# A change to a kernel

A Trainium2 kernel in Tile for eight cores. Each change is traced through the code before it is run; then its result is given, and at the end why.

## The kernel

This version passes the check below.

~~~python
import concourse.bass as bass
import concourse.tile as tile
from concourse import mybir
from concourse.replica_groups import get_cc_xor_peer_info
F32 = mybir.dt.float32
BF = mybir.dt.bfloat16
ALU = mybir.AluOpType
ACT = mybir.ActivationFunctionType
AX = mybir.AxisListType
ALL = ("core_a", "core_b", "hbm")
def input_shard_spec():
    return {"x": (ALL, None, None), "adj": (ALL, None, None)}
def kernel(tc, ins, outs):
    nc = tc.nc
    out = outs[0]
    x, adj = ins["x"], ins["adj"]
    v, s, g, pe = nc.vector, nc.scalar, nc.gpsimd, nc.tensor
    with (
        tc.tile_pool(name="const", bufs=1) as cp,
        tc.tile_pool(name="work", bufs=2) as wp,
        tc.tile_pool(name="small", bufs=2) as sp,
        tc.psum_pool(name="ps", bufs=8) as pp,
    ):
        def bank(shape, dt=F32):
            return pp.tile(shape, dt, tag="b", name="b")
        xs, adjs = [], []
        for n in range(2):
            xs.append(cp.tile([128, 4, 256], BF, name=f"x{n}"))
            adjs.append(cp.tile([128, 4, 512], BF, name=f"adj{n}"))
        w1 = cp.tile([128, 4, 256], BF, name="w1")
        w2 = cp.tile([128, 2, 512], BF, name="w2")
        ew = cp.tile([128, 2, 4, 256], BF, name="ew")
        ow = cp.tile([128, 2, 256], BF, name="ow")
        rw = cp.tile([128, 2, 4], BF, name="rw")
        b1c = cp.tile([128, 4], BF, name="b1c")
        ebc = cp.tile([128, 4, 2], BF, name="ebc")
        gam = cp.tile([128, 512], BF, name="gam")
        bet = cp.tile([128, 512], BF, name="bet")
        b2b = cp.tile([128, 256], BF, name="b2b")
        rbb = cp.tile([128, 4], BF, name="rbb")
        obb = cp.tile([128, 256], BF, name="obb")
        nwb = cp.tile([128, 256], BF, name="nwb")
        def row(name):
            t = ins[name]
            return t[:].rearrange("(o f) -> o f", o=1).partition_broadcast(128)
        g.dma_start(out=xs[0][:], in_=x[0].rearrange("(p j) d -> p j d", j=4))
        for j in range(4):
            nc.sync.dma_start(
                out=adjs[0][:, j, :], in_=adj[0].rearrange("(p j) d -> p j d", j=4)[:, j, :]
            )
        nc.sync.dma_start(out=w1[:], in_=ins["L0_gnn_W1"][:, :].rearrange("(a p) d -> p a d", p=128))
        nc.sync.dma_start(out=w2[:], in_=ins["L0_gnn_W2"][:, :].rearrange("(a p) d -> p a d", p=128))
        ident = cp.tile([128, 128], BF, name="ident")
        v.memset(ident[:], 0.0)
        g.affine_select(
            out=ident[:], in_=ident[:], compare_op=ALU.not_equal, fill=1.0, base=0,
            pattern=[[-1, 128]], channel_multiplier=1,
        )
        onec = cp.tile([128, 1], BF, name="onec")
        v.memset(onec[:], 1.0)
        mhalf = cp.tile([128, 4], F32, name="mhalf")
        v.memset(mhalf[:], -0.5)
        wins0 = cp.tile([128, 4], F32, name="wins0")
        for e in range(4):
            v.memset(wins0[:, e:e + 1], float(e))
        g.dma_start(out=gam[:], in_=row("L0_gnn_gamma"))
        g.dma_start(out=bet[:], in_=row("L0_gnn_beta"))
        nc.sync.dma_start(out=b1c[:], in_=ins["L0_gnn_b1"][:].rearrange("(a p) -> p a", p=128))
        nc.sync.dma_start(out=xs[1][:], in_=x[1].rearrange("(p j) d -> p j d", j=4))
        nc.sync.dma_start(out=adjs[1][:], in_=adj[1].rearrange("(p j) d -> p j d", j=4))
        g.dma_start(out=b2b[:], in_=row("L0_gnn_b2"))
        nc.sync.dma_start(out=rw[:], in_=ins["L0_ffn_router_w"][:, :].rearrange("(a p) e -> p a e", p=128))
        for e in range(4):
            nc.sync.dma_start(out=ew[:, :, e, :], in_=ins["L0_ffn_expert_w"][e].rearrange("(a p) h -> p a h", p=128))
        nc.sync.dma_start(out=ebc[:], in_=ins["L0_ffn_expert_b"][:, :].rearrange("e (a p) -> p e a", p=128))
        nc.sync.dma_start(out=ow[:], in_=ins["L0_ffn_out_w"][:, :].rearrange("(a p) h -> p a h", p=128))
        g.dma_start(out=rbb[:], in_=row("L0_ffn_router_b"))
        g.dma_start(out=obb[:], in_=row("L0_ffn_out_b"))
        g.dma_start(out=nwb[:], in_=row("L0_ffn_norm_w"))
        def rsqrt(dst, src, scale, eps):
            w = dst.shape[-1]
            t = sp.tile([128, w], F32, name="rsq_t")
            g.tensor_scalar(out=t[:], in0=src, scalar1=scale, scalar2=eps, op0=ALU.mult, op1=ALU.add)
            g.tensor_tensor(out=dst, in0=t[:], in1=mhalf[:, :w], op=ALU.pow)
        def layernorm(src, dst, tag):
            st = sp.tile([128, 4, 6], F32, name=f"st_{tag}")
            mv = sp.tile([128, 4, 2], F32, name=f"mv_{tag}")
            rs = sp.tile([128, 4], F32, name=f"rs_{tag}")
            for j in range(4):
                v.bn_stats(out=st[:, j, :], in_=src[:, j, :])
                v.bn_aggr(out=mv[:, j, :], in_=st[:, j, :])
            rsqrt(rs[:], mv[:, :, 1], 1.0, 1e-5)
            for j in range(4):
                v.tensor_scalar(
                    out=dst[:, j, :], in0=src[:, j, :], scalar1=mv[:, j, 0:1], scalar2=rs[:, j:j + 1],
                    op0=ALU.subtract, op1=ALU.mult,
                )
        HT, HB, Gm, dn, dnb, xln, xb = [], [], [], [], [], [], []
        def prep(n):
            ht = wp.tile([128, 4, 512], BF, name="ht")
            hb = wp.tile([128, 4, 512], BF, name="hb")
            cnt = sp.tile([128, 4], F32, name="cnt")
            be = sp.tile([128, 4], F32, name="be")
            wc = sp.tile([128, 4], BF, name="wc")
            for kk in range(2):
                tp = bank([128, 2, 512], BF)
                for k2 in range(2):
                    k = 2 * kk + k2
                    for j in range(4):
                        pe.transpose(
                            out=tp[:, k2, j * 128:(j + 1) * 128],
                            in_=adjs[n][:, j, k * 128:(k + 1) * 128], identity=ident[:],
                        )
                s.copy(out=wc[:, 2 * kk:2 * kk + 2], in_=tp[:, :, 0])
                for k2 in range(2):
                    k = 2 * kk + k2
                    v.tensor_scalar(
                        out=ht[:, k, :], in0=tp[:, k2, :], scalar1=0.0, scalar2=0.0,
                        op0=ALU.not_equal, op1=ALU.add, accum_out=cnt[:, k:k + 1],
                    )
            v.tensor_scalar(out=be[:], in0=cnt[:], scalar1=1.0, scalar2=None, op0=ALU.max)
            v.reciprocal(out=be[:], in_=be[:])
            for k in range(4):
                v.tensor_scalar(out=hb[:, k, :], in0=ht[:, k, :], scalar1=be[:, k:k + 1], scalar2=None, op0=ALU.mult)
            dps = bank([128, 4])
            for j in range(4):
                for k in range(4):
                    pe.matmul(dps[:, j:j + 1], lhsT=ht[:, k, j * 128:(j + 1) * 128], rhs=wc[:, k:k + 1],
                              start=(k == 0), stop=(k == 3))
            d0 = sp.tile([128, 4], F32, name="d0")
            v.tensor_scalar(out=d0[:], in0=dps[:], scalar1=1.2e-38, scalar2=None, op0=ALU.max)
            v.reciprocal(out=d0[:], in_=d0[:])
            dnc = sp.tile([128, 4], F32, name="dnc")
            v.scalar_tensor_tensor(out=dnc[:], in0=dps[:], scalar=0.0, in1=d0[:], op0=ALU.is_gt, op1=ALU.mult)
            dnh = sp.tile([128, 4], BF, name="dnh")
            v.tensor_copy(out=dnh[:], in_=dnc[:])
            dbp = bank([128, 512])
            for j in range(4):
                pe.matmul(dbp[:, j * 128:(j + 1) * 128], lhsT=dnh[:, j:j + 1].to_broadcast([128, 128]), rhs=ident[:],
                          start=True, stop=True)
            db = wp.tile([128, 512], BF, name="db")
            s.copy(out=db[:], in_=dbp[:])
            gs = wp.tile([128, 4, 512], BF, name="gs")
            for i in range(4):
                gp = bank([128, 512 - 128 * i])
                for k in range(4):
                    pe.matmul(gp[:], lhsT=ht[:, k, i * 128:(i + 1) * 128], rhs=hb[:, k, i * 128:512],
                              start=(k == 0), stop=(k == 3))
                if i % 2 == 0:
                    s.copy(out=gs[:, i, i * 128:512], in_=gp[:])
                else:
                    v.tensor_copy(out=gs[:, i, i * 128:512], in_=gp[:])
            lp = bank([128, 6, 128], BF)
            o = 0
            for i in range(1, 4):
                o0 = o
                for j in range(i):
                    pe.transpose(out=lp[:, o, :], in_=gs[:, j, i * 128:(i + 1) * 128], identity=ident[:])
                    o += 1
                v.tensor_copy(out=gs[:, i, 0:i * 128], in_=lp[:, o0:o, :].rearrange("p a b -> p (a b)"))
            HT.append(ht); Gm.append(gs); dn.append(dnc); dnb.append(db)
        def ln1(n):
            xl = wp.tile([128, 4, 256], BF, name="xln")
            layernorm(xs[n], xl, "a")
            xbt = wp.tile([128, 4, 256], BF, name="xb")
            for j in range(4):
                g.tensor_tensor(out=xbt[:, j, :], in0=xs[n][:, j, :], in1=b2b[:], op=ALU.add)
            g.tensor_tensor(out=xbt[:], in0=xbt[:], in1=xl[:], op=ALU.add)
            xln.append(xl); xb.append(xbt)
        w1t = cp.tile([128, 2, 512], BF, name="w1t")
        w2t = cp.tile([128, 4, 256], BF, name="w2t")
        bWb = cp.tile([128, 256], F32, name="bWb")
        def weights():
            tp = bank([128, 2, 512], BF)
            for d in range(2):
                for a in range(4):
                    pe.transpose(out=tp[:, d, a * 128:(a + 1) * 128], in_=w1[:, a, d * 128:(d + 1) * 128],
                                 identity=ident[:])
            s.copy(out=w1t[:], in_=tp[:])
            w2g = cp.tile([128, 2, 512], F32, name="w2g")
            w2b = cp.tile([128, 2, 512], BF, name="w2b")
            sm = cp.tile([128, 2], F32, name="w2sum")
            bw = cp.tile([128, 2], F32, name="w2bw")
            w2c = cp.tile([128, 2, 512], BF, name="w2c")
            for a in range(2):
                v.scalar_tensor_tensor(out=w2g[:, a, :], in0=w2[:, a, :], scalar=1.0, in1=gam[:], op0=ALU.mult,
                                       op1=ALU.mult, accum_out=sm[:, a:a + 1])
                v.scalar_tensor_tensor(out=w2b[:, a, :], in0=w2[:, a, :], scalar=1.0, in1=bet[:], op0=ALU.mult,
                                       op1=ALU.mult, accum_out=bw[:, a:a + 1])
            v.tensor_scalar(out=sm[:], in0=sm[:], scalar1=1.0 / 512, scalar2=None, op0=ALU.mult)
            for a in range(2):
                v.tensor_scalar(out=w2c[:, a, :], in0=w2g[:, a, :], scalar1=sm[:, a:a + 1], scalar2=None,
                                op0=ALU.subtract)
            bwh = cp.tile([128, 2], BF, name="w2bwh")
            v.tensor_copy(out=bwh[:], in_=bw[:])
            tp2 = bank([128, 4, 256], BF)
            for h in range(4):
                for a in range(2):
                    pe.transpose(out=tp2[:, h, a * 128:(a + 1) * 128], in_=w2c[:, a, h * 128:(h + 1) * 128],
                                 identity=ident[:])
            s.copy(out=w2t[:], in_=tp2[:])
            bp = bank([128, 256])
            for a in range(2):
                pe.matmul(bp[:, a * 128:(a + 1) * 128], lhsT=bwh[:, a:a + 1].to_broadcast([128, 128]), rhs=ident[:],
                          start=True, stop=True)
            s.copy(out=bWb[:], in_=bp[:])
        x2s, xfs, xfo, ress = [], [], [], []
        def gnn(n):
            gs, xl = Gm[n], xln[n]
            tt = wp.tile([128, 2, 512], BF, name="tt")
            for d in range(2):
                tps = bank([128, 512])
                for k in range(4):
                    pe.matmul(tps[:], lhsT=xl[:, k, d * 128:(d + 1) * 128], rhs=gs[:, k, :],
                              start=(k == 0), stop=(k == 3))
                v.tensor_tensor(out=tt[:, d, :], in0=tps[:], in1=dnb[n][:], op=ALU.mult)
            rt = wp.tile([128, 4, 512], BF, name="rt")
            sq = wp.tile([128, 4, 512], BF, name="sq")
            for h in range(4):
                zp = bank([128, 512])
                for d in range(2):
                    pe.matmul(zp[:], lhsT=w1t[:, d, h * 128:(h + 1) * 128], rhs=tt[:, d, :],
                              start=(d == 0), stop=(d == 1))
                s.activation(out=rt[:, h, :], in_=zp[:], func=ACT.Relu, bias=b1c[:, h:h + 1])
                v.tensor_tensor(out=sq[:, h, :], in0=rt[:, h, :], in1=rt[:, h, :], op=ALU.mult)
            stp = bank([128, 8])
            for j in range(4):
                for h in range(4):
                    pe.matmul(stp[:, j:j + 1], lhsT=rt[:, h, j * 128:(j + 1) * 128], rhs=onec[:],
                              start=(h == 0), stop=(h == 3))
                for h in range(4):
                    pe.matmul(stp[:, 4 + j:5 + j], lhsT=sq[:, h, j * 128:(j + 1) * 128], rhs=onec[:],
                              start=(h == 0), stop=(h == 3))
            mu = sp.tile([128, 8], F32, name="mu")
            v.tensor_scalar(out=mu[:], in0=stp[:], scalar1=1.0 / 512, scalar2=None, op0=ALU.mult)
            m2 = sp.tile([128, 4], F32, name="m2")
            v.tensor_tensor(out=m2[:], in0=mu[:, 0:4], in1=mu[:, 0:4], op=ALU.mult)
            v.tensor_tensor(out=m2[:], in0=mu[:, 4:8], in1=m2[:], op=ALU.subtract)
            v.tensor_scalar(out=m2[:], in0=m2[:], scalar1=0.0, scalar2=None, op0=ALU.max)
            rs = sp.tile([128, 4], F32, name="rsg")
            rsqrt(rs[:], m2[:], 1.0, 1e-5)
            y0 = wp.tile([128, 4, 256], BF, name="y0")
            for jj in range(2):
                yp = bank([128, 2, 256])
                for j2 in range(2):
                    j = 2 * jj + j2
                    for h in range(4):
                        pe.matmul(yp[:, j2, :], lhsT=rt[:, h, j * 128:(j + 1) * 128], rhs=w2t[:, h, :],
                                  start=(h == 0), stop=(h == 3))
                for j2 in range(2):
                    j = 2 * jj + j2
                    v.scalar_tensor_tensor(out=y0[:, j, :], in0=yp[:, j2, :], scalar=rs[:, j:j + 1], in1=bWb[:],
                                           op0=ALU.mult, op1=ALU.add)
            x2 = wp.tile([128, 4, 256], BF, name="x2")
            for jj in range(2):
                op_ = bank([128, 2, 256])
                for j2 in range(2):
                    j = 2 * jj + j2
                    for k in range(4):
                        pe.matmul(op_[:, j2, :], lhsT=gs[:, k, j * 128:(j + 1) * 128], rhs=y0[:, k, :],
                                  start=(k == 0), stop=(k == 3))
                for j2 in range(2):
                    j = 2 * jj + j2
                    v.scalar_tensor_tensor(out=x2[:, j, :], in0=op_[:, j2, :], scalar=dn[n][:, j:j + 1],
                                           in1=xb[n][:, j, :], op0=ALU.mult, op1=ALU.add)
            x2s.append(x2)
        def ffn(n):
            x2 = x2s[n]
            xf = wp.tile([128, 4, 256], BF, name="xf")
            layernorm(x2, xf, "b")
            xo = wp.tile([128, 4, 256], BF, name="xo")
            for j in range(4):
                g.tensor_tensor(out=xo[:, j, :], in0=xf[:, j, :], in1=obb[:], op=ALU.add)
            tp = bank([128, 2, 512], BF)
            for j in range(4):
                for d in range(2):
                    pe.transpose(out=tp[:, d, j * 128:(j + 1) * 128], in_=xf[:, j, d * 128:(d + 1) * 128],
                                 identity=ident[:])
            xt = wp.tile([128, 2, 512], BF, name="xt")
            s.copy(out=xt[:], in_=tp[:])
            lp = bank([128, 4, 4])
            for j in range(4):
                for d in range(2):
                    pe.matmul(lp[:, j, :], lhsT=xt[:, d, j * 128:(j + 1) * 128], rhs=rw[:, d, :],
                              start=(d == 0), stop=(d == 1))
            L = sp.tile([128, 4, 4], F32, name="L")
            v.tensor_tensor(out=L[:], in0=lp[:], in1=rbb[:].unsqueeze(1).to_broadcast([128, 4, 4]), op=ALU.add)
            w = sp.tile([128, 4, 4], F32, name="wins")
            first = True
            for sh in range(1, 4):
                c = 4 - sh
                gt = sp.tile([128, 4, c], F32, name=f"gt{sh}")
                v.tensor_tensor(out=gt[:], in0=L[:, :, 0:c], in1=L[:, :, sh:4], op=ALU.is_ge)
                if first:
                    base = wins0[:].unsqueeze(1)
                    v.tensor_tensor(out=w[:, :, 0:c], in0=gt[:], in1=base[:, :, 0:c].to_broadcast([128, 4, c]), op=ALU.add)
                    v.memset(w[:, :, 3:4], 3.0)
                    first = False
                else:
                    v.tensor_tensor(out=w[:, :, 0:c], in0=w[:, :, 0:c], in1=gt[:], op=ALU.add)
                v.tensor_tensor(out=w[:, :, sh:4], in0=w[:, :, sh:4], in1=gt[:], op=ALU.subtract)
            sel = sp.tile([128, 4, 4], F32, name="sel")
            v.tensor_scalar(out=sel[:], in0=w[:], scalar1=1.5, scalar2=None, op0=ALU.is_ge)
            sl = sp.tile([128, 4, 4], F32, name="sl")
            v.tensor_tensor(out=sl[:], in0=sel[:], in1=L[:], op=ALU.mult)
            S = sp.tile([128, 4], F32, name="S")
            v.tensor_reduce(out=S[:], in_=sl[:], axis=AX.X, op=ALU.add)
            th = sp.tile([128, 4, 4], F32, name="th")
            v.scalar_tensor_tensor(out=th[:], in0=S[:].unsqueeze(2).to_broadcast([128, 4, 4]), scalar=-0.5, in1=L[:],
                                   op0=ALU.mult, op1=ALU.add)
            s.activation(out=th[:], in_=th[:], func=ACT.Tanh)
            v.tensor_scalar(out=th[:], in0=th[:], scalar1=0.5, scalar2=0.5, op0=ALU.mult, op1=ALU.add)
            mk = sp.tile([128, 4, 4], BF, name="mk")
            v.tensor_tensor(out=mk[:], in0=th[:], in1=sel[:], op=ALU.mult)
            cb = wp.tile([128, 2, 512], BF, name="cb")
            for e in range(4):
                mp = bank([128, 512])
                for j in range(4):
                    pe.matmul(mp[:, j * 128:(j + 1) * 128], lhsT=mk[:, j, e:e + 1].to_broadcast([128, 128]),
                              rhs=ident[:], start=True, stop=True)
                mb = wp.tile([128, 512], BF, name="mb")
                s.copy(out=mb[:], in_=mp[:])
                ht = wp.tile([128, 2, 512], BF, name="hte")
                for hh in range(2):
                    ep = bank([128, 512])
                    for d in range(2):
                        pe.matmul(ep[:], lhsT=ew[:, d, e, hh * 128:(hh + 1) * 128], rhs=xt[:, d, :],
                                  start=(d == 0), stop=(d == 1))
                    s.activation(out=ht[:, hh, :], in_=ep[:], func=ACT.Silu, bias=ebc[:, e, hh:hh + 1])
                mbb = mb[:].unsqueeze(1).to_broadcast([128, 2, 512])
                if e == 0:
                    v.tensor_tensor(out=cb[:], in0=ht[:], in1=mbb, op=ALU.mult)
                else:
                    v.tensor_tensor(out=ht[:], in0=ht[:], in1=mbb, op=ALU.mult)
                    v.tensor_tensor(out=cb[:], in0=cb[:], in1=ht[:], op=ALU.add)
            res = wp.tile([128, 4, 256], BF, name="res")
            y = wp.tile([128, 4, 256], BF, name="y")
            ys = wp.tile([128, 4, 256], BF, name="ys")
            yn = wp.tile([128, 4, 256], BF, name="yn")
            ss = sp.tile([128, 4], F32, name="ss")
            ri = sp.tile([128, 4], F32, name="ri")
            for j in range(4):
                fp = bank([128, 256])
                for hh in range(2):
                    pe.matmul(fp[:], lhsT=cb[:, hh, j * 128:(j + 1) * 128], rhs=ow[:, hh, :],
                              start=(hh == 0), stop=(hh == 1))
                v.tensor_tensor(out=y[:, j, :], in0=fp[:], in1=xo[:, j, :], op=ALU.add)
                s.activation(out=ys[:, j, :], in_=y[:, j, :], func=ACT.Square, accum_out=ss[:, j:j + 1])
                g.tensor_tensor(out=yn[:, j, :], in0=y[:, j, :], in1=nwb[:], op=ALU.mult)
            rsqrt(ri[:], ss[:], 1.0 / 256, 1e-6)
            for j in range(4):
                v.scalar_tensor_tensor(out=res[:, j, :], in0=yn[:, j, :], scalar=ri[:, j:j + 1], in1=x2[:, j, :],
                                       op0=ALU.mult, op1=ALU.add)
            ress.append(res)
        recv = cp.tile([128, 7, 2, 1024], BF, name="recv")
        prep(0)
        ln1(0)
        weights()
        gnn(0)
        prep(1)
        ln1(1)
        ffn(0)
        gnn(1)
        ffn(1)
        Pool, SP = mybir.EngineType.Pool, mybir.EngineType.SP
        with tc.collective(replica_groups=[list(range(8))], shared_outs=[recv[:]], sems=2) as cc:
            for n in range(2):
                for arm in tc.SwitchCoreId([Pool, SP], n=512):
                    r = arm.logical % 8
                    if r == 0:
                        nc.sync.dma_start(out=out[n].rearrange("(p j) d -> p (j d)", j=4), in_=ress[n][:].rearrange("p j d -> p (j d)"))
                        inc = 0
                        for q in range(1, 8):
                            inc += get_cc_xor_peer_info(arm.logical % 128 + q, q, node_id_4=arm.node_id_4).peer_dma_mask.bit_count()
                        cc.wait_entry_barrier(synchronizes=[recv[:]])
                        cc.wait_inc(cc.sems[n], inc, acquire=[recv[:, :, n, :]])
                        for q in range(1, 8):
                            nc.sync.dma_start(out=out[2 * q + n].rearrange("(p j) d -> p (j d)", j=4), in_=recv[:, q - 1, n, :])
                    else:
                        info = get_cc_xor_peer_info(arm.logical % 128, r, node_id_4=arm.node_id_4)
                        cc.remote_dma(
                            recv[:, r - 1, n, :], ress[n][:].rearrange("p j d -> p (j d)"), remote_sem=cc.sems[n],
                            pid=info.peer_pid, routing_id=info.peer_routing_id, dma_engine_mask=info.peer_dma_mask,
                        )
~~~

## The check

Each version is built for the chip and then run in the instruction-level simulator with its race detector on. The run must end, and the outputs must be finite and agree with the reference within bounds. A version can fail by a data race, a semaphore race, a deadlock, NaN or inf, wrong values, a read of memory that it has not written, or a refusal by the build. The simulator fills memory that was never written with NaN and refuses most reads of bytes that still belong to an earlier tile. Tile gives a tile its slot at its first write; tiles of one tag take their slots in the order in which the code first writes them, while other ready work may be reordered; a deadlock over slots is found when the kernel is built.

## Change 1, to the kernel above

~~~diff
--- before.py
+++ after.py
@@ -43,15 +43,29 @@
         def row(name):
             t = ins[name]
             return t[:].rearrange("(o f) -> o f", o=1).partition_broadcast(128)
-        g.dma_start(out=xs[0][:], in_=x[0].rearrange("(p j) d -> p j d", j=4))
-        for j in range(4):
-            nc.sync.dma_start(
-                out=adjs[0][:, j, :], in_=adj[0].rearrange("(p j) d -> p j d", j=4)[:, j, :]
-            )
+        s.preload_act_table_set("silu_and_others")
+        adj0 = adj[0].rearrange("(p j) d -> p j d", j=4)
+        nc.sync.dma_start(out=xs[0][:], in_=x[0].rearrange("(p j) d -> p j d", j=4))
+        for jj in range(2):
+            nc.sync.dma_start(out=adjs[0][:, 2 * jj:2 * jj + 2, :], in_=adj0[:, 2 * jj:2 * jj + 2, :])
         nc.sync.dma_start(out=w1[:], in_=ins["L0_gnn_W1"][:, :].rearrange("(a p) d -> p a d", p=128))
+        nc.sync.dma_start(out=xs[1][:], in_=x[1].rearrange("(p j) d -> p j d", j=4))
+        nc.sync.dma_start(out=adjs[1][:], in_=adj[1].rearrange("(p j) d -> p j d", j=4))
         nc.sync.dma_start(out=w2[:], in_=ins["L0_gnn_W2"][:, :].rearrange("(a p) d -> p a d", p=128))
+        nc.sync.dma_start(out=b1c[:], in_=ins["L0_gnn_b1"][:].rearrange("(a p) -> p a", p=128))
+        nc.sync.dma_start(out=gam[:], in_=row("L0_gnn_gamma"))
+        nc.sync.dma_start(out=bet[:], in_=row("L0_gnn_beta"))
+        nc.sync.dma_start(out=b2b[:], in_=row("L0_gnn_b2"))
+        nc.sync.dma_start(out=rw[:], in_=ins["L0_ffn_router_w"][:, :].rearrange("(a p) e -> p a e", p=128))
+        nc.sync.dma_start(out=rbb[:], in_=row("L0_ffn_router_b"))
+        nc.sync.dma_start(out=ebc[:], in_=ins["L0_ffn_expert_b"][:, :].rearrange("e (a p) -> p e a", p=128))
+        for e in range(4):
+            nc.sync.dma_start(out=ew[:, :, e, :], in_=ins["L0_ffn_expert_w"][e].rearrange("(a p) h -> p a h", p=128))
+        nc.sync.dma_start(out=ow[:], in_=ins["L0_ffn_out_w"][:, :].rearrange("(a p) h -> p a h", p=128))
+        nc.sync.dma_start(out=obb[:], in_=row("L0_ffn_out_b"))
+        nc.sync.dma_start(out=nwb[:], in_=row("L0_ffn_norm_w"))
         ident = cp.tile([128, 128], BF, name="ident")
-        v.memset(ident[:], 0.0)
+        g.memset(ident[:], 0.0)
         g.affine_select(
             out=ident[:], in_=ident[:], compare_op=ALU.not_equal, fill=1.0, base=0,
             pattern=[[-1, 128]], channel_multiplier=1,
@@ -60,68 +74,70 @@
         v.memset(onec[:], 1.0)
         mhalf = cp.tile([128, 4], F32, name="mhalf")
         v.memset(mhalf[:], -0.5)
-        wins0 = cp.tile([128, 4], F32, name="wins0")
-        for e in range(4):
-            v.memset(wins0[:, e:e + 1], float(e))
-        g.dma_start(out=gam[:], in_=row("L0_gnn_gamma"))
-        g.dma_start(out=bet[:], in_=row("L0_gnn_beta"))
-        nc.sync.dma_start(out=b1c[:], in_=ins["L0_gnn_b1"][:].rearrange("(a p) -> p a", p=128))
-        nc.sync.dma_start(out=xs[1][:], in_=x[1].rearrange("(p j) d -> p j d", j=4))
-        nc.sync.dma_start(out=adjs[1][:], in_=adj[1].rearrange("(p j) d -> p j d", j=4))
-        g.dma_start(out=b2b[:], in_=row("L0_gnn_b2"))
-        nc.sync.dma_start(out=rw[:], in_=ins["L0_ffn_router_w"][:, :].rearrange("(a p) e -> p a e", p=128))
-        for e in range(4):
-            nc.sync.dma_start(out=ew[:, :, e, :], in_=ins["L0_ffn_expert_w"][e].rearrange("(a p) h -> p a h", p=128))
-        nc.sync.dma_start(out=ebc[:], in_=ins["L0_ffn_expert_b"][:, :].rearrange("e (a p) -> p e a", p=128))
-        nc.sync.dma_start(out=ow[:], in_=ins["L0_ffn_out_w"][:, :].rearrange("(a p) h -> p a h", p=128))
-        g.dma_start(out=rbb[:], in_=row("L0_ffn_router_b"))
-        g.dma_start(out=obb[:], in_=row("L0_ffn_out_b"))
-        g.dma_start(out=nwb[:], in_=row("L0_ffn_norm_w"))
-        def rsqrt(dst, src, scale, eps):
+        thr = cp.tile([128, 4, 4], F32, name="thr")
+        v.memset(thr[:], 0.0)
+        for i in range(4):
+            v.memset(thr[:, i, i:i + 1], 1.0)
+            if i:
+                v.memset(thr[:, i, 0:i], -1.2e-38)
+        def rsqrt(dst, src, eps, floor=None):
             w = dst.shape[-1]
-            t = sp.tile([128, w], F32, name="rsq_t")
-            g.tensor_scalar(out=t[:], in0=src, scalar1=scale, scalar2=eps, op0=ALU.mult, op1=ALU.add)
+            t = sp.tile([128, w], F32, name=f"rsq_t{w}")
+            if floor is None:
+                g.tensor_scalar(out=t[:], in0=src, scalar1=eps, scalar2=None, op0=ALU.add)
+            else:
+                g.tensor_scalar(out=t[:], in0=src, scalar1=floor, scalar2=eps, op0=ALU.max, op1=ALU.add)
             g.tensor_tensor(out=dst, in0=t[:], in1=mhalf[:, :w], op=ALU.pow)
-        def layernorm(src, dst, tag):
+        def layernorm(src, dst, tag, eng=None):
             st = sp.tile([128, 4, 6], F32, name=f"st_{tag}")
             mv = sp.tile([128, 4, 2], F32, name=f"mv_{tag}")
             rs = sp.tile([128, 4], F32, name=f"rs_{tag}")
-            for j in range(4):
-                v.bn_stats(out=st[:, j, :], in_=src[:, j, :])
-                v.bn_aggr(out=mv[:, j, :], in_=st[:, j, :])
-            rsqrt(rs[:], mv[:, :, 1], 1.0, 1e-5)
-            for j in range(4):
-                v.tensor_scalar(
+            for jj in range(2):
+                for j in (2 * jj, 2 * jj + 1):
+                    v.bn_stats(out=st[:, j, :], in_=src[:, j, :])
+                    v.bn_aggr(out=mv[:, j, :], in_=st[:, j, :])
+                rsqrt(rs[:, 2 * jj:2 * jj + 2], mv[:, 2 * jj:2 * jj + 2, 1], 1e-5)
+            for j in range(4):
+                (eng or v).tensor_scalar(
                     out=dst[:, j, :], in0=src[:, j, :], scalar1=mv[:, j, 0:1], scalar2=rs[:, j:j + 1],
                     op0=ALU.subtract, op1=ALU.mult,
                 )
-        HT, HB, Gm, dn, dnb, xln, xb = [], [], [], [], [], [], []
-        def prep(n):
+        st_ = [dict(), dict()]
+        def prep_h(n):
+            hs = wp.tile([128, 4, 512], BF, name="hs")
+            for j in range(4):
+                v.tensor_scalar(out=hs[:, j, :], in0=adjs[n][:, j, :], scalar1=0.0, scalar2=None, op0=ALU.not_equal)
             ht = wp.tile([128, 4, 512], BF, name="ht")
-            hb = wp.tile([128, 4, 512], BF, name="hb")
-            cnt = sp.tile([128, 4], F32, name="cnt")
-            be = sp.tile([128, 4], F32, name="be")
-            wc = sp.tile([128, 4], BF, name="wc")
+            cps = bank([128, 8])
             for kk in range(2):
                 tp = bank([128, 2, 512], BF)
                 for k2 in range(2):
                     k = 2 * kk + k2
                     for j in range(4):
-                        pe.transpose(
-                            out=tp[:, k2, j * 128:(j + 1) * 128],
-                            in_=adjs[n][:, j, k * 128:(k + 1) * 128], identity=ident[:],
-                        )
-                s.copy(out=wc[:, 2 * kk:2 * kk + 2], in_=tp[:, :, 0])
-                for k2 in range(2):
-                    k = 2 * kk + k2
-                    v.tensor_scalar(
-                        out=ht[:, k, :], in0=tp[:, k2, :], scalar1=0.0, scalar2=0.0,
-                        op0=ALU.not_equal, op1=ALU.add, accum_out=cnt[:, k:k + 1],
-                    )
-            v.tensor_scalar(out=be[:], in0=cnt[:], scalar1=1.0, scalar2=None, op0=ALU.max)
+                        pe.transpose(out=tp[:, k2, j * 128:(j + 1) * 128], in_=hs[:, j, k * 128:(k + 1) * 128],
+                                     identity=ident[:])
+                if kk == 0:
+                    s.copy(out=ht[:, 0:2, :], in_=tp[:])
+                else:
+                    v.tensor_copy(out=ht[:, 2:4, :], in_=tp[:])
+            for k in range(4):
+                for j in range(4):
+                    pe.matmul(cps[:, k:k + 1], lhsT=hs[:, j, k * 128:(k + 1) * 128], rhs=onec[:],
+                              start=(j == 0), stop=(j == 3))
+                pe.matmul(cps[:, 4 + k:5 + k], lhsT=adjs[n][:, 0, k * 128:(k + 1) * 128], rhs=ident[:, 0:1],
+                          start=True, stop=True)
+            be = sp.tile([128, 4], F32, name="be")
+            wc = sp.tile([128, 4], BF, name="wc")
+            v.tensor_scalar(out=be[:], in0=cps[:, 0:4], scalar1=1.0, scalar2=None, op0=ALU.max)
+            v.tensor_copy(out=wc[:], in_=cps[:, 4:8])
             v.reciprocal(out=be[:], in_=be[:])
-            for k in range(4):
-                v.tensor_scalar(out=hb[:, k, :], in0=ht[:, k, :], scalar1=be[:, k:k + 1], scalar2=None, op0=ALU.mult)
+            st_[n].update(hs=hs, ht=ht, be=be, wc=wc)
+        def ln1(n):
+            xl = wp.tile([128, 4, 256], BF, name="xln")
+            layernorm(xs[n], xl, "a")
+            st_[n].update(xl=xl)
+        def deg(n):
+            ht, wc = st_[n]["ht"], st_[n]["wc"]
             dps = bank([128, 4])
             for j in range(4):
                 for k in range(4):
@@ -140,50 +156,46 @@
                           start=True, stop=True)
             db = wp.tile([128, 512], BF, name="db")
             s.copy(out=db[:], in_=dbp[:])
-            gs = wp.tile([128, 4, 512], BF, name="gs")
-            for i in range(4):
-                gp = bank([128, 512 - 128 * i])
-                for k in range(4):
-                    pe.matmul(gp[:], lhsT=ht[:, k, i * 128:(i + 1) * 128], rhs=hb[:, k, i * 128:512],
-                              start=(k == 0), stop=(k == 3))
-                if i % 2 == 0:
-                    s.copy(out=gs[:, i, i * 128:512], in_=gp[:])
-                else:
-                    v.tensor_copy(out=gs[:, i, i * 128:512], in_=gp[:])
-            lp = bank([128, 6, 128], BF)
-            o = 0
-            for i in range(1, 4):
-                o0 = o
-                for j in range(i):
-                    pe.transpose(out=lp[:, o, :], in_=gs[:, j, i * 128:(i + 1) * 128], identity=ident[:])
-                    o += 1
-                v.tensor_copy(out=gs[:, i, 0:i * 128], in_=lp[:, o0:o, :].rearrange("p a b -> p (a b)"))
-            HT.append(ht); Gm.append(gs); dn.append(dnc); dnb.append(db)
-        def ln1(n):
-            xl = wp.tile([128, 4, 256], BF, name="xln")
-            layernorm(xs[n], xl, "a")
+            st_[n].update(dn=dnc, db=db)
+        def xbias(n):
             xbt = wp.tile([128, 4, 256], BF, name="xb")
             for j in range(4):
                 g.tensor_tensor(out=xbt[:, j, :], in0=xs[n][:, j, :], in1=b2b[:], op=ALU.add)
-            g.tensor_tensor(out=xbt[:], in0=xbt[:], in1=xl[:], op=ALU.add)
-            xln.append(xl); xb.append(xbt)
+                g.tensor_tensor(out=xbt[:, j, :], in0=xbt[:, j, :], in1=st_[n]["xl"][:, j, :], op=ALU.add)
+            st_[n].update(xb=xbt)
+        def edges(n, src):
+            hs, be = st_[n]["hs"], st_[n]["be"]
+            ms = wp.tile([128, 4, 256], BF, name="ms")
+            for kk in range(2):
+                mp = bank([128, 2, 256])
+                for k2 in range(2):
+                    k = 2 * kk + k2
+                    for j in range(4):
+                        pe.matmul(mp[:, k2, :], lhsT=hs[:, j, k * 128:(k + 1) * 128], rhs=src[:, j, :],
+                                  start=(j == 0), stop=(j == 3))
+                for k2 in range(2):
+                    k = 2 * kk + k2
+                    s.activation(out=ms[:, k, :], in_=mp[:, k2, :], func=ACT.Copy, scale=be[:, k:k + 1])
+            return ms
         w1t = cp.tile([128, 2, 512], BF, name="w1t")
         w2t = cp.tile([128, 4, 256], BF, name="w2t")
         bWb = cp.tile([128, 256], F32, name="bWb")
-        def weights():
+        def weights1():
             tp = bank([128, 2, 512], BF)
             for d in range(2):
                 for a in range(4):
                     pe.transpose(out=tp[:, d, a * 128:(a + 1) * 128], in_=w1[:, a, d * 128:(d + 1) * 128],
                                  identity=ident[:])
             s.copy(out=w1t[:], in_=tp[:])
+        def weights2():
             w2g = cp.tile([128, 2, 512], F32, name="w2g")
             w2b = cp.tile([128, 2, 512], BF, name="w2b")
             sm = cp.tile([128, 2], F32, name="w2sum")
             bw = cp.tile([128, 2], F32, name="w2bw")
             w2c = cp.tile([128, 2, 512], BF, name="w2c")
+            r512 = 512.0 ** 0.5
             for a in range(2):
-                v.scalar_tensor_tensor(out=w2g[:, a, :], in0=w2[:, a, :], scalar=1.0, in1=gam[:], op0=ALU.mult,
+                v.scalar_tensor_tensor(out=w2g[:, a, :], in0=w2[:, a, :], scalar=r512, in1=gam[:], op0=ALU.mult,
                                        op1=ALU.mult, accum_out=sm[:, a:a + 1])
                 v.scalar_tensor_tensor(out=w2b[:, a, :], in0=w2[:, a, :], scalar=1.0, in1=bet[:], op0=ALU.mult,
                                        op1=ALU.mult, accum_out=bw[:, a:a + 1])
@@ -204,16 +216,21 @@
                 pe.matmul(bp[:, a * 128:(a + 1) * 128], lhsT=bwh[:, a:a + 1].to_broadcast([128, 128]), rhs=ident[:],
                           start=True, stop=True)
             s.copy(out=bWb[:], in_=bp[:])
-        x2s, xfs, xfo, ress = [], [], [], []
-        def gnn(n):
-            gs, xl = Gm[n], xln[n]
+            g.tensor_scalar(out=nwb[:], in0=nwb[:], scalar1=16.0, scalar2=None, op0=ALU.mult)
+        def conv1(n):
+            ht = st_[n]["ht"]
+            ms = edges(n, st_[n]["xl"])
+            deg(n)
             tt = wp.tile([128, 2, 512], BF, name="tt")
             for d in range(2):
                 tps = bank([128, 512])
                 for k in range(4):
-                    pe.matmul(tps[:], lhsT=xl[:, k, d * 128:(d + 1) * 128], rhs=gs[:, k, :],
+                    pe.matmul(tps[:], lhsT=ms[:, k, d * 128:(d + 1) * 128], rhs=ht[:, k, :],
                               start=(k == 0), stop=(k == 3))
-                v.tensor_tensor(out=tt[:, d, :], in0=tps[:], in1=dnb[n][:], op=ALU.mult)
+                v.tensor_tensor(out=tt[:, d, :], in0=tps[:], in1=st_[n]["db"][:], op=ALU.mult)
+            st_[n].update(tt=tt)
+        def hidden(n):
+            tt = st_[n]["tt"]
             rt = wp.tile([128, 4, 512], BF, name="rt")
             sq = wp.tile([128, 4, 512], BF, name="sq")
             for h in range(4):
@@ -228,17 +245,18 @@
                 for h in range(4):
                     pe.matmul(stp[:, j:j + 1], lhsT=rt[:, h, j * 128:(j + 1) * 128], rhs=onec[:],
                               start=(h == 0), stop=(h == 3))
+            for j in range(4):
                 for h in range(4):
                     pe.matmul(stp[:, 4 + j:5 + j], lhsT=sq[:, h, j * 128:(j + 1) * 128], rhs=onec[:],
                               start=(h == 0), stop=(h == 3))
-            mu = sp.tile([128, 8], F32, name="mu")
-            v.tensor_scalar(out=mu[:], in0=stp[:], scalar1=1.0 / 512, scalar2=None, op0=ALU.mult)
+            mu = sp.tile([128, 4], F32, name="mu")
             m2 = sp.tile([128, 4], F32, name="m2")
-            v.tensor_tensor(out=m2[:], in0=mu[:, 0:4], in1=mu[:, 0:4], op=ALU.mult)
-            v.tensor_tensor(out=m2[:], in0=mu[:, 4:8], in1=m2[:], op=ALU.subtract)
-            v.tensor_scalar(out=m2[:], in0=m2[:], scalar1=0.0, scalar2=None, op0=ALU.max)
+            v.tensor_copy(out=mu[:], in_=stp[:, 0:4])
+            v.scalar_tensor_tensor(out=m2[:], in0=mu[:], scalar=-1.0 / 512, in1=mu[:], op0=ALU.mult, op1=ALU.mult)
+            v.tensor_tensor(out=m2[:], in0=stp[:, 4:8], in1=m2[:], op=ALU.add)
             rs = sp.tile([128, 4], F32, name="rsg")
-            rsqrt(rs[:], m2[:], 1.0, 1e-5)
+            for jj in range(2):
+                rsqrt(rs[:, 2 * jj:2 * jj + 2], m2[:, 2 * jj:2 * jj + 2], 512e-5, 0.0)
             y0 = wp.tile([128, 4, 256], BF, name="y0")
             for jj in range(2):
                 yp = bank([128, 2, 256])
@@ -251,33 +269,36 @@
                     j = 2 * jj + j2
                     v.scalar_tensor_tensor(out=y0[:, j, :], in0=yp[:, j2, :], scalar=rs[:, j:j + 1], in1=bWb[:],
                                            op0=ALU.mult, op1=ALU.add)
+            st_[n].update(y0=y0)
+        def conv2(n):
+            ht = st_[n]["ht"]
+            ms = edges(n, st_[n]["y0"])
             x2 = wp.tile([128, 4, 256], BF, name="x2")
             for jj in range(2):
                 op_ = bank([128, 2, 256])
                 for j2 in range(2):
                     j = 2 * jj + j2
                     for k in range(4):
-                        pe.matmul(op_[:, j2, :], lhsT=gs[:, k, j * 128:(j + 1) * 128], rhs=y0[:, k, :],
+                        pe.matmul(op_[:, j2, :], lhsT=ht[:, k, j * 128:(j + 1) * 128], rhs=ms[:, k, :],
                                   start=(k == 0), stop=(k == 3))
                 for j2 in range(2):
                     j = 2 * jj + j2
-                    v.scalar_tensor_tensor(out=x2[:, j, :], in0=op_[:, j2, :], scalar=dn[n][:, j:j + 1],
-                                           in1=xb[n][:, j, :], op0=ALU.mult, op1=ALU.add)
-            x2s.append(x2)
-        def ffn(n):
-            x2 = x2s[n]
+                    v.scalar_tensor_tensor(out=x2[:, j, :], in0=op_[:, j2, :], scalar=st_[n]["dn"][:, j:j + 1],
+                                           in1=st_[n]["xb"][:, j, :], op0=ALU.mult, op1=ALU.add)
+            st_[n].update(x2=x2)
+        def route(n):
+            x2 = st_[n]["x2"]
             xf = wp.tile([128, 4, 256], BF, name="xf")
             layernorm(x2, xf, "b")
-            xo = wp.tile([128, 4, 256], BF, name="xo")
-            for j in range(4):
-                g.tensor_tensor(out=xo[:, j, :], in0=xf[:, j, :], in1=obb[:], op=ALU.add)
             tp = bank([128, 2, 512], BF)
-            for j in range(4):
-                for d in range(2):
-                    pe.transpose(out=tp[:, d, j * 128:(j + 1) * 128], in_=xf[:, j, d * 128:(d + 1) * 128],
-                                 identity=ident[:])
             xt = wp.tile([128, 2, 512], BF, name="xt")
-            s.copy(out=xt[:], in_=tp[:])
+            for jj in range(2):
+                for j in (2 * jj, 2 * jj + 1):
+                    for d in range(2):
+                        pe.transpose(out=tp[:, d, j * 128:(j + 1) * 128], in_=xf[:, j, d * 128:(d + 1) * 128],
+                                     identity=ident[:])
+            for d in range(2):
+                s.copy(out=xt[:, d, :], in_=tp[:, d, :])
             lp = bank([128, 4, 4])
             for j in range(4):
                 for d in range(2):
@@ -285,100 +306,125 @@
                               start=(d == 0), stop=(d == 1))
             L = sp.tile([128, 4, 4], F32, name="L")
             v.tensor_tensor(out=L[:], in0=lp[:], in1=rbb[:].unsqueeze(1).to_broadcast([128, 4, 4]), op=ALU.add)
-            w = sp.tile([128, 4, 4], F32, name="wins")
-            first = True
-            for sh in range(1, 4):
-                c = 4 - sh
-                gt = sp.tile([128, 4, c], F32, name=f"gt{sh}")
-                v.tensor_tensor(out=gt[:], in0=L[:, :, 0:c], in1=L[:, :, sh:4], op=ALU.is_ge)
-                if first:
-                    base = wins0[:].unsqueeze(1)
-                    v.tensor_tensor(out=w[:, :, 0:c], in0=gt[:], in1=base[:, :, 0:c].to_broadcast([128, 4, c]), op=ALU.add)
-                    v.memset(w[:, :, 3:4], 3.0)
-                    first = False
-                else:
-                    v.tensor_tensor(out=w[:, :, 0:c], in0=w[:, :, 0:c], in1=gt[:], op=ALU.add)
-                v.tensor_tensor(out=w[:, :, sh:4], in0=w[:, :, sh:4], in1=gt[:], op=ALU.subtract)
-            sel = sp.tile([128, 4, 4], F32, name="sel")
-            v.tensor_scalar(out=sel[:], in0=w[:], scalar1=1.5, scalar2=None, op0=ALU.is_ge)
+            D = sp.tile([128, 4, 4, 4], F32, name="D")
+            v.tensor_tensor(out=D[:], in0=L[:].unsqueeze(2).to_broadcast([128, 4, 4, 4]),
+                            in1=L[:].unsqueeze(3).to_broadcast([128, 4, 4, 4]), op=ALU.subtract)
+            v.tensor_tensor(out=D[:], in0=D[:], in1=thr[:].unsqueeze(1).to_broadcast([128, 4, 4, 4]), op=ALU.is_gt)
+            rank = sp.tile([128, 4, 4], F32, name="rank")
+            v.tensor_reduce(out=rank[:], in_=D[:], axis=AX.X, op=ALU.add)
             sl = sp.tile([128, 4, 4], F32, name="sl")
-            v.tensor_tensor(out=sl[:], in0=sel[:], in1=L[:], op=ALU.mult)
+            v.scalar_tensor_tensor(out=sl[:], in0=rank[:], scalar=1.5, in1=L[:], op0=ALU.is_lt, op1=ALU.mult)
             S = sp.tile([128, 4], F32, name="S")
             v.tensor_reduce(out=S[:], in_=sl[:], axis=AX.X, op=ALU.add)
             th = sp.tile([128, 4, 4], F32, name="th")
             v.scalar_tensor_tensor(out=th[:], in0=S[:].unsqueeze(2).to_broadcast([128, 4, 4]), scalar=-0.5, in1=L[:],
                                    op0=ALU.mult, op1=ALU.add)
+            sel = sp.tile([128, 4, 4], F32, name="sel")
+            v.tensor_scalar(out=sel[:], in0=rank[:], scalar1=1.5, scalar2=None, op0=ALU.is_lt)
             s.activation(out=th[:], in_=th[:], func=ACT.Tanh)
-            v.tensor_scalar(out=th[:], in0=th[:], scalar1=0.5, scalar2=0.5, op0=ALU.mult, op1=ALU.add)
             mk = sp.tile([128, 4, 4], BF, name="mk")
-            v.tensor_tensor(out=mk[:], in0=th[:], in1=sel[:], op=ALU.mult)
+            v.scalar_tensor_tensor(out=mk[:], in0=th[:], scalar=1.0, in1=sel[:], op0=ALU.add, op1=ALU.mult)
+            st_[n].update(xf=xf, xt=xt, mk=mk)
+        def experts(n):
+            xt, mk = st_[n]["xt"], st_[n]["mk"]
             cb = wp.tile([128, 2, 512], BF, name="cb")
+            hts = []
             for e in range(4):
-                mp = bank([128, 512])
-                for j in range(4):
-                    pe.matmul(mp[:, j * 128:(j + 1) * 128], lhsT=mk[:, j, e:e + 1].to_broadcast([128, 128]),
-                              rhs=ident[:], start=True, stop=True)
-                mb = wp.tile([128, 512], BF, name="mb")
-                s.copy(out=mb[:], in_=mp[:])
-                ht = wp.tile([128, 2, 512], BF, name="hte")
+                ht = wp.tile([128, 2, 512], BF, name=f"hte{e}")
                 for hh in range(2):
                     ep = bank([128, 512])
                     for d in range(2):
                         pe.matmul(ep[:], lhsT=ew[:, d, e, hh * 128:(hh + 1) * 128], rhs=xt[:, d, :],
                                   start=(d == 0), stop=(d == 1))
                     s.activation(out=ht[:, hh, :], in_=ep[:], func=ACT.Silu, bias=ebc[:, e, hh:hh + 1])
+                hts.append(ht)
+                mp = bank([128, 512])
+                for j in range(4):
+                    pe.matmul(mp[:, j * 128:(j + 1) * 128], lhsT=mk[:, j, e:e + 1].to_broadcast([128, 128]),
+                              rhs=ident[:], start=True, stop=True)
+                mb = wp.tile([128, 512], BF, name="mb")
+                s.activation(out=mb[:], in_=mp[:], func=ACT.Copy, scale=0.5)
                 mbb = mb[:].unsqueeze(1).to_broadcast([128, 2, 512])
                 if e == 0:
                     v.tensor_tensor(out=cb[:], in0=ht[:], in1=mbb, op=ALU.mult)
                 else:
                     v.tensor_tensor(out=ht[:], in0=ht[:], in1=mbb, op=ALU.mult)
                     v.tensor_tensor(out=cb[:], in0=cb[:], in1=ht[:], op=ALU.add)
-            res = wp.tile([128, 4, 256], BF, name="res")
-            y = wp.tile([128, 4, 256], BF, name="y")
-            ys = wp.tile([128, 4, 256], BF, name="ys")
-            yn = wp.tile([128, 4, 256], BF, name="yn")
-            ss = sp.tile([128, 4], F32, name="ss")
-            ri = sp.tile([128, 4], F32, name="ri")
-            for j in range(4):
-                fp = bank([128, 256])
-                for hh in range(2):
-                    pe.matmul(fp[:], lhsT=cb[:, hh, j * 128:(j + 1) * 128], rhs=ow[:, hh, :],
-                              start=(hh == 0), stop=(hh == 1))
-                v.tensor_tensor(out=y[:, j, :], in0=fp[:], in1=xo[:, j, :], op=ALU.add)
-                s.activation(out=ys[:, j, :], in_=y[:, j, :], func=ACT.Square, accum_out=ss[:, j:j + 1])
-                g.tensor_tensor(out=yn[:, j, :], in0=y[:, j, :], in1=nwb[:], op=ALU.mult)
-            rsqrt(ri[:], ss[:], 1.0 / 256, 1e-6)
-            for j in range(4):
-                v.scalar_tensor_tensor(out=res[:, j, :], in0=yn[:, j, :], scalar=ri[:, j:j + 1], in1=x2[:, j, :],
-                                       op0=ALU.mult, op1=ALU.add)
-            ress.append(res)
-        recv = cp.tile([128, 7, 2, 1024], BF, name="recv")
-        prep(0)
-        ln1(0)
-        weights()
-        gnn(0)
-        prep(1)
-        ln1(1)
-        ffn(0)
-        gnn(1)
-        ffn(1)
+            st_[n].update(cb=cb)
+        def finish(n):
+            cb, xf, x2 = st_[n]["cb"], st_[n]["xf"], st_[n]["x2"]
+            res = []
+            for jj in range(2):
+                fp = bank([128, 2, 256])
+                pe.matmul(fp[:], lhsT=ident[:], rhs=xf[:, 2 * jj:2 * jj + 2, :], start=True, stop=False)
+                pe.matmul(fp[:], lhsT=ident[:], rhs=obb[:].unsqueeze(1).to_broadcast([128, 2, 256]), start=False, stop=False)
+                for j2 in range(2):
+                    j = 2 * jj + j2
+                    for hh in range(2):
+                        pe.matmul(fp[:, j2, :], lhsT=cb[:, hh, j * 128:(j + 1) * 128], rhs=ow[:, hh, :],
+                                  start=False, stop=(hh == 1 and j2 == 1))
+                r_ = wp.tile([128, 2, 256], BF, name=f"res{jj}")
+                ys = wp.tile([128, 256], BF, name="ys")
+                yn = wp.tile([128, 2, 256], BF, name="yn")
+                ss = sp.tile([128, 2], F32, name="ss")
+                ri = sp.tile([128, 2], F32, name="ri")
+                for j2 in range(2):
+                    s.activation(out=ys[:], in_=fp[:, j2, :], func=ACT.Square, accum_out=ss[:, j2:j2 + 1])
+                rsqrt(ri[:], ss[:], 256e-6)
+                for j2 in range(2):
+                    j = 2 * jj + j2
+                    v.scalar_tensor_tensor(out=yn[:, j2, :], in0=fp[:, j2, :], scalar=ri[:, j2:j2 + 1], in1=nwb[:],
+                                           op0=ALU.mult, op1=ALU.mult)
+                    v.tensor_tensor(out=r_[:, j2, :], in0=yn[:, j2, :], in1=x2[:, j, :], op=ALU.add)
+                res.append(r_)
+            st_[n].update(res=res)
+        recv = cp.tile([128, 4, 7, 512], BF, name="recv")
         Pool, SP = mybir.EngineType.Pool, mybir.EngineType.SP
-        with tc.collective(replica_groups=[list(range(8))], shared_outs=[recv[:]], sems=2) as cc:
-            for n in range(2):
+        with tc.collective(replica_groups=[list(range(8))], shared_outs=[recv[:]], sems=4) as cc:
+            def half(i, jj):
+                return out[i].rearrange("(p j) d -> p (j d)", j=4)[:, 512 * jj:512 * jj + 512]
+            def send(n, jj):
+                slot = 2 * n + jj
+                src = st_[n]["res"][jj][:].rearrange("p j d -> p (j d)")
                 for arm in tc.SwitchCoreId([Pool, SP], n=512):
                     r = arm.logical % 8
                     if r == 0:
-                        nc.sync.dma_start(out=out[n].rearrange("(p j) d -> p (j d)", j=4), in_=ress[n][:].rearrange("p j d -> p (j d)"))
+                        nc.sync.dma_start(out=half(n, jj), in_=src)
                         inc = 0
                         for q in range(1, 8):
                             inc += get_cc_xor_peer_info(arm.logical % 128 + q, q, node_id_4=arm.node_id_4).peer_dma_mask.bit_count()
-                        cc.wait_entry_barrier(synchronizes=[recv[:]])
-                        cc.wait_inc(cc.sems[n], inc, acquire=[recv[:, :, n, :]])
+                        if slot == 0:
+                            cc.wait_entry_barrier(synchronizes=[recv[:]])
+                        cc.wait_inc(cc.sems[slot], inc, acquire=[recv[:, slot, :, :]])
                         for q in range(1, 8):
-                            nc.sync.dma_start(out=out[2 * q + n].rearrange("(p j) d -> p (j d)", j=4), in_=recv[:, q - 1, n, :])
+                            nc.sync.dma_start(out=half(2 * q + n, jj), in_=recv[:, slot, q - 1, :])
                     else:
                         info = get_cc_xor_peer_info(arm.logical % 128, r, node_id_4=arm.node_id_4)
                         cc.remote_dma(
-                            recv[:, r - 1, n, :], ress[n][:].rearrange("p j d -> p (j d)"), remote_sem=cc.sems[n],
+                            recv[:, slot, r - 1, :], src, remote_sem=cc.sems[slot],
                             pid=info.peer_pid, routing_id=info.peer_routing_id, dma_engine_mask=info.peer_dma_mask,
                         )
+            prep_h(0)
+            ln1(0)
+            weights1()
+            conv1(0)
+            xbias(0)
+            weights2()
+            prep_h(1)
+            hidden(0)
+            ln1(1)
+            conv2(0)
+            conv1(1)
+            xbias(1)
+            route(0)
+            hidden(1)
+            experts(0)
+            conv2(1)
+            finish(0)
+            send(0, 0)
+            send(0, 1)
+            route(1)
+            experts(1)
+            finish(1)
+            send(1, 0)
+            send(1, 1)
~~~

### Trace

1. The hunks, in order.
 - Loads: every load moves to `nc.sync`, adj[0] comes in two pieces, an activation table preload is added, and `ident` is cleared by `g.memset`.
 - Constants: `wins0` goes and `thr` [128,4,4] arrives. `rsqrt` takes `eps, floor`, and `layernorm` works in two halves.
 - `prep` becomes `prep_h` with `hs`, `ht`, `cps`, `be`, `wc`. The Gram matrix `gs` goes and `edges` with `ms` replaces it.
 - `weights2` scales by `r512` and multiplies `nwb` by 16.
 - `hidden` forms the variance from raw sums.
 - `route` has `D`, `rank`, `sel`. `experts` has tags `hte0..3`. `finish` adds xf and obb on PE into `fp`.
 - The collective gets 4 semaphores, `recv` [128,4,7,512], and surrounds all compute.

2. Loads. Does a broadcast row moved from Pool to SP need a cast, which only the software path does? The passing code already loads `L0_gnn_b1`, `L0_ffn_expert_b` and x[1] into BF tiles on `nc.sync`, so those sources are already BF. The dtypes of gamma, beta and the other rows are not printed; nothing shows them to differ. The adj pieces for jj=0,1 cover rows 0:2 and 2:4. `s.preload_act_table_set("silu_and_others")` has no operands in memory; its builder check is not shown. The name follows the Trainium skill's naming of sets in "ScalarE: Activation LUTs".

3. `prep_h`. `hs` is adj != 0. `cps[:, k]` sums hs[:,j,edges]^T times ones over j=0..3, which is the old edge count. `cps[:, 4+k]` uses lhsT=adjs[:,0,·] and rhs=ident[:,0:1]: it selects partition 0, j=0, that is node 0, the same as the old `tp[:, :, 0]`. Are the groups safe in one bank? Each start=True clears bits of the whole bank, as "PSUM — Partial Sum Buffer" in the Trainium skill states, but not data, and the previous column's four matmuls have all been issued in order before it. No group is open across another. `stp` in `hidden` and `mp` in `edges` run the same sequential way.

4. Does the slot order lock up? `cps` is created before the two `tp` tiles but first written after them; 8 banks hold tp, tp, cps together. Elsewhere at most a few banks live at once, and each is drained by instructions printed before the next phase. The `ms` tag has 2 slots and 4 tiles: conv1(0), conv2(0), conv1(1), conv2(1). The third needs the first released, whose last reader is conv1(0)'s matmul, earlier in the code. `hs`, `ht`, `be`, `dnc`, `xb`, `res0`, `res1`, `hte0..3` have one tile per n, two slots each. `yn`, `ss`, `ri`, `mb` are short-lived. No cycle.

5. Convolution algebra. Old: G = ht^T diag(be) ht. New: ms[edge,d] = be * sum over nodes hs*src, with hs[:,j,·] and src[:,j,:] both at node 4p+j. Then `tt` contracts ms[:,k,dcols] with ht[:,k,:], whose columns are j*128+p. conv2 uses ht[:,k,j block] as lhsT and gives nodes of block j on partitions. Orders agree, and `dn`, `db` come from `deg` before use. `ACT.Copy` with `scale=be[:, k:k+1]` is a per-partition F32 pointer, a legal operand of ACTIVATE.

6. Scales. m2 = sumsq − sum²/512 = 512·var; floor 0, plus 512e-5, power −0.5 gives rstd/√512. `w2g` carries √512, and `sm` is the sum of that scaled product, so centring holds; `bWb` is unscaled. In `finish`, (ss+256e-6)^−0.5 is 1/16 of the wanted factor and nwb carries 16. The nwb scaling is in `weights2`, after its load and before `finish(0)`. The Pool operands `mv`, `m2`, `ss` and `nwb` are in SBUF. Two-column `rsqrt` uses mhalf[:, :2]. The factors cancel.

7. Routing. D[i,k] = L_k − L_i. For k=i thr is 1.0, so 0 is not counted; for k<i thr is −1.2e-38, so a tie counts; for k>i it is strict. The first row i=0 is [1,0,0,0]; a middle row i=2 is [−ε,−ε,1,0]; the last is [−ε,−ε,−ε,1]. rank < 1.5 keeps ranks 0 and 1, the old wins ≥ 1.5 with the same tie rule. Too many dimensions? in0 steps [4,0,1], in1 steps [4,1,0]: three free dimensions, which the `s3s3d3_tt` layout holds. mk = (tanh+1)·sel, and mb takes scale 0.5: the old value.

8. `finish`. The first matmul writes all 512 columns of fp with start=True; xf[:,2jj:2jj+2,:] is 512 wide. The obb matmul adds over both halves with a step-0 moving operand. The cb·ow matmuls add to 256 columns each with start=False, all bits set. Sum: xf+obb+ffn. No other start lands in that bank meanwhile. Do ACT and DVE collide on fp? Square reads precede the `ri` that DVE's read needs within the tile, and Tile serialises same-bank pairs. Each DVE instruction has one PSUM input.

9. Space. `recv` is 4·7·512·2 = 28672 bytes, unchanged. The work pool comes to roughly 95 KiB and constants to about 70 KiB: far under 208 KiB.

10. Collective. Slot s has its own `cc.sems[s]`, and core r=0 waits for the sum of seven mask counts, so no increments of two slots mix. Each peer writes recv[:, slot, r−1, :] once. Could the single `wait_entry_barrier` at slot 0 leave slots 1..3 unordered? Its `synchronizes=[recv[:]]` covers all four slots, and every later acquire is of a part of recv, so Tile orders it behind. Could core 0 hang in send(0,0) with Pool work of route(1) pending? Peers' sends need their own finish(0) and core 0's readiness, given at entry rather than after route(1). The internals of `tc.collective` are not printed.

11. Output map. half(2q+n, jj) takes 512 columns at 512·jj, rows j=2jj and 2jj+1, matching `res{jj}`. For q=1..7 and n, jj in {0,1} all blocks are covered, and core 0's own by `half(n, jj)`. The sources `res0`, `res1` of n=0 are not overwritten by n=1, which has the other slot.

12. Weighing. No printed line leads to a failure. The riskiest new access is the recv acquire of slots 1..3 without its own barrier call, closed by `synchronizes=[recv[:]]`. The residue is builder acceptance of the preload and of compute inside the collective. The forecast is a pass.

Verdict before the run: it passes the check (chance of passing: 80 in 100).

### Result

The version passed the check.

## Why change 1 passed

A near version read memory that it had not written, or went out of bounds:

~~~text
concourse.bass_interp.WorkerFailure: Worker process crashed during simulation: 1 (exit code 1), 2 (exit code 1), 3 (exit code 1), 4 (exit code 1), 5 (exit code 1), 6 (exit code 1), 7 (exit code 1), 8 (exit code 1)
Worker 1 raised RuntimeError: Attempt to read data for sbuf tensor w2t_164 (id: 28) accessed memory that's uninitialized
(The other workers' errors are in this exception's `raised`, and on stderr.)
~~~

From that version to this one:

~~~diff
--- before.py
+++ after.py
@@ -410,8 +410,8 @@
             conv1(0)
             xbias(0)
+            weights2()
             prep_h(1)
             hidden(0)
             ln1(1)
-            weights2()
             conv2(0)
             conv1(1)
~~~

A place where this change could break was the order of the new calls. The change splits `weights()` into `weights1()` and `weights2()` and places them by hand. `hidden(n)` reads `w2t` in `rhs=w2t[:, h, :]` and `bWb` in `in1=bWb[:]`. Only `weights2()` writes them, in `s.copy(out=w2t[:], in_=tp2[:])` and `s.copy(out=bWb[:], in_=bp[:])`. Tile derives dependencies from the order in which the code issues accesses, so a read traced before its writer gets no edge to wait on it. This rule comes from the code and from how Tile tracks reads and writes.

Here `weights2()` stands after `xbias(0)` and before `hidden(0)`, so the matmuls on `w2t` follow its copy. The earlier kernel was protected likewise by `weights()` before `gnn(0)`.

The near version had `weights2()` after `ln1(1)`, hence after `hidden(0)`. Its message names "sbuf tensor w2t_164" as "uninitialized" for worker 1; all eight workers crashed, and the errors of the other seven are not printed. The only code that reads `w2t` is the `yp` matmul of `hidden(n)`, which is first called as `hidden(0)`; the message does not name the instruction. `bWb` would have been unwritten there too (not run). The third output, `nwb` times 16, is first needed in `finish(0)`, which either position precedes.

On a chip. No chip run of this version is shown, and a pass in the simulator leaves that open.

The trace in hindsight. The forecast was right, but no step made the check that separates the two versions. Step 6 places `weights2` only against the load of `nwb` and "before `finish(0)`", which concerns `nwb` too; the nearer deadline is `hidden(0)`, which reads `w2t` and `bWb`. Step 12 named the `recv` acquire as riskiest instead.

Recounted: the work pool is 48640 bytes times 2 buffers, 95 KiB; `recv` is 28672 bytes in both layouts; the `ms` order and the `thr` rows hold.

Steps 2 and 10 rested on unprinted builder and collective internals. The result settles acceptance of the preload, of compute inside the collective and of the single entry barrier for the build and simulator only.

To carry over. When a change splits a setup helper and moves its calls by hand, list every tile each part writes and confirm that the call stands before the first stage that reads any of them, not just the latest reader.
